# A change to a kernel

A Trainium2 kernel in raw Bass. Each change is traced through the code before it is run; then its result is given, and at the end why.

## The inputs

The reference program's inputs, by name, type and shape:

~~~text
x: float32 [32, 32, 512]
itok_Bx16_0_63: int32 [32, 16]
itok_B_207_1644: int32 [32]
itok_B_0_15: int32 [32]
condB_scale: float32 [32]
itok_Bx4096x4096_0_255: int32 [32, 512, 512]
condB_wscale: float32 [32]
itok_Bx4096_0_255: int32 [32, 512]
condB_bscale: float32 [32]
itok_B_3_7: int32 [32]
_lenS: int32 [32]
L0_cond_Wq: float32 [4096, 512]
L0_cond_Wk: float32 [1024, 512]
L0_cond_Wv: float32 [1024, 512]
L0_cond_Wo: float32 [512, 4096]
L0_cond_q_norm_w: float32 [128]
L0_cond_k_norm_w: float32 [128]
L0_cond_k_cache: float32 [64, 32, 8, 128]
L0_cond_v_cache: float32 [64, 32, 8, 128]
L1_cond_weights: float32 [16, 32, 32]
L2_cond_weight: float32 [512, 512]
L2_cond_bias: float32 [512]
L3_cond_A: float32 [8, 512, 16]
L3_cond_B: float32 [8, 16, 512]
~~~

## The kernel

This version passes the check below. Parts that the changes do not touch are left out, as marked.

~~~python
import numpy as np
import concourse.bass as bass
from concourse import mybir
from contextlib import ExitStack
F32 = mybir.dt.float32
I32 = mybir.dt.int32
BF16 = mybir.dt.bfloat16
ALU = mybir.AluOpType
ACT = mybir.ActivationFunctionType
AX = mybir.AxisListType
B, S, HID = 32, 32, 512
D, HQ, HK = 128, 32, 8
REP = HQ // HK
PAGES, PSIZE, NPP = 64, 32, 16
L = NPP * PSIZE
KEYS = L + S
P = 128
KC = HID // P
BT = P // S
TILES = B // BT
GH = 2
GROUPS = HK // GH
QH = GH * REP
ROUNDS = GROUPS * TILES
PAIRS = BT * GH
HALF = PAIRS // 2
CH = L // P
PCOLS = (CH + 1) * P
QKV = (QH + 2 * GH) * D
NORMED = QH + GH
CONDS, NAD, RANK = 16, 8, 16
SCALE = 1.0 / float(np.sqrt(D))
EPS = 1e-6
MASKED = -1e30
TWO_PI = 2.0 * np.pi
# ... lines 36 to 41 stand in the diff
    key_pos = np.concatenate([np.arange(L), np.full(S, -2.0 ** 31)]).astype(np.float32)
    inv_freq = (1.0 / np.float32(10000.0) ** (np.arange(0, D, 2, dtype=np.float32) / np.float32(D))).astype(np.float32)
    lane = np.arange(P)
    cols = np.zeros((P, 8), np.float32)
    cols[:, 0] = lane % S
    cols[:, 1] = lane // RANK
    cols[:, 2] = -0.5
    return {
        "c_ident": np.eye(P, dtype=np.float32),
        "c_key_pos": np.broadcast_to(key_pos, (P, KEYS)).copy(),
# ... lines 52 to 54 left out
def build(nc, t):
    ctx = ExitStack()
    with ctx:
        def sb(name, shape, dt=F32):
            return ctx.enter_context(nc.sbuf_tensor(name + "_sb", shape, dt))
        def sem(name):
            return ctx.enter_context(nc.semaphore(name))
        ident = sb("ident", [P, P])
        key_pos = sb("key_pos", [P, KEYS])
        cols = sb("cols", [P, 8])
        acc = sb("acc", [P, TILES, HID])
        wqkv = sb("wqkv", [P, KC, QKV])
        wo = sb("wo", [P, QH, HID])
        xT = sb("xT", [P, KC, P])
        qraw = sb("qraw", [P, NORMED, D])
        rope_a = sb("rope_a", [P, NORMED, D])
        rope_b = sb("rope_b", [P, NORMED, D])
# ... lines 72 to 80 left out
        kv = sb("kv", [P, BT, CH, 2 * GH * D])
# ... lines 82 to 89 left out
        oT = sb("oT", [P, QH, BT, S])
        page_rows = sb("page_rows", [P, GROUPS, B * CH], I32)
        rows_now = sb("rows_now", [P, BT, CH], I32)
        lens = sb("lens", [P, B])
        mask = sb("mask", [P, BT, KEYS], BF16)
        rope_c = sb("rope_c", [P, TILES, 2, D])
        rope_s = sb("rope_s", [P, TILES, 2, D])
        wT = sb("wT", [P, KC, HID])
        wq_in = sb("wq_in", [P, KC * HID], I32)
        dscale = sb("dscale", [P, B])
        small = sb("small", [P, 8, B])
        bias_row = sb("bias_row", [P, HID])
        psum = ctx.enter_context(nc.psum_tensor("psum", [P, 8 * 512], F32))
# ... lines 103 to 158 stand in the diff
                sp.wait_ge(s["v_sb"], m + 1)
                sp.sem_inc(s["sync_waits"], 1)
                sp.wait_ge(s["pv_done"], m * PAIRS)
# ... lines 162 to 181 stand in the diff
            sp.dma_start(aid_i[:], t["aid_rep"]).then_inc(s["tabs_in"], 16)
# ... lines 183 to 198 stand in the diff
                po.sem_inc(s["pool_waits"], 1)
                po.tensor_scalar(varr[:], ssq[:], 1.0 / D, EPS, ALU.mult, ALU.add).then_inc(s["var_done"], 1)
# ... lines 201 to 215 stand in the diff
                    po.sem_inc(s["pool_waits"], 1)
                    for c in range(CH):
# ... lines 218 to 228 stand in the diff
            cos_t = qrope[:, 4:8, :].rearrange("p h d -> p (h d)")
            act.wait_ge(s["angles"], 1)
            nc.scalar.activation(sin_t, sin_t, ACT.Sin)
            nc.scalar.activation(cos_t, cos_t, ACT.Sin).then_inc(s["achain"], 1)
            def take_proj(m, first=False):
# ... lines 234 to 241 stand in the diff
                nc.scalar.copy(qraw[:, QH:NORMED, :].rearrange("p h d -> p (h d)"), bank(MA, GH * D)).then_inc(s["raw_a"], 1)
                if not first:
                    act.wait_ge(s["vnew_in"], m * (16 * BT))
                nc.scalar.copy(v_nat[:], psum[:, 512 * MA + GH * D:512 * (MA + 1)]).then_inc(s["v_sb"], 1)
            def squares(m):
# ... lines 247 to 249 left out
                for h in range(NORMED):
                    ins = nc.scalar.activation(squared[:, h, :], qraw[:, h, :], ACT.Square, accum_out=ssq[:, h:h + 1])
                ins.then_inc(s["ssq_done"], 1)
            def take_queries(n):
                act.wait_ge(s["qt_psum"], 2 * n + 1)
                nc.scalar.copy(qT[:, 0].rearrange("p b (j s) -> p j b s", j=REP),
                               bank(MA).rearrange("p (j b s) -> p j b s", j=REP, b=BT)).then_inc(s["qt_sb_a"], 1)
                act.wait_ge(s["kn_psum"], n + 1)
                nc.scalar.copy(kT_new[:].rearrange("p h k -> p (h k)"), bank(MA, GH * P)).then_inc(s["kn_sb"], 1)
            def keys(n, i):
                act.wait_ge(s["kt_psum"], n * PAIRS + (i + 1))
                nc.scalar.copy(kT[:, i % 2, :], bank(KT)).then_inc(s["kt_sb"], 1)
# ... lines 262 to 266 left out
            def round_(n, last):
                for i in range(PAIRS + 2):
                    if i + 1 < PAIRS:
                        keys(n, i + 1)
                    if i < PAIRS:
                        act.wait_ge(s["s_done"], n * PAIRS + (i + 1))
# ... lines 273 to 283 stand in the diff
                if not last:
                    take_queries(n + 1)
                    keys(n + 1, 0)
                take_outputs(n, 1)
            def take_outputs(n, half):
                act.wait_ge(s["ot_psum"], 2 * n + (half + 1))
                nb = BT // 2
                nc.scalar.copy(oT[:, :, nb * half:nb * (half + 1), :].rearrange("p h b s -> p b h s"),
                               bank(MB).rearrange("p (b h s) -> p b h s", b=nb, h=QH)).then_inc(s["ot_sb"], 1)
# ... lines 293 to 303 stand in the diff
            def chained(ins):
# ... lines 305 to 318 stand in the diff
            HD = D // 2
            ang = rope_b[:, 0:4, :].rearrange("p h d -> p (h d)")
            turns = rope_b[:, 4:8, :].rearrange("p h d -> p (h d)")
            for i in range(TILES):
                chained(nc.vector.tensor_scalar(ang[:, HD * i:HD * (i + 1)], rope_a[:, 0, 0:HD], small[:, 6, i:i + 1], None, ALU.mult))
            for quarter, dst in ((0.0, qrope[:, 0:4, :]), (0.25, qrope[:, 4:8, :])):
                r = dst.rearrange("p h d -> p (h d)")
                chained(nc.vector.tensor_scalar(turns, ang, 1.0 / TWO_PI, quarter, ALU.mult, ALU.add))
                chained(nc.vector.tensor_scalar(turns, turns, ROUNDER, None, ALU.add))
                chained(nc.vector.tensor_scalar(turns, turns, -ROUNDER, None, ALU.add))
# ... lines 329 to 333 left out
                ins = nc.vector.tensor_scalar(r, r, PI_F, -PI_F, ALU.min, ALU.max)
                if not quarter:
                    chained(ins)
            ins.then_inc(s["angles"], 1)
            v.wait_ge(s["achain"], 1)
            sin_t = qrope[:, 0:4, :].rearrange("p h d -> p (h d)").rearrange("p (t d) -> p t d", t=TILES)
            cos_t = qrope[:, 4:8, :].rearrange("p h d -> p (h d)").rearrange("p (t d) -> p t d", t=TILES)
            for kind in range(2):
                w1 = rope_a[:, 1 + kind, 0:HD].unsqueeze(1).to_broadcast([P, TILES, HD])
                w2 = rope_a[:, 1 + kind, HD:D].unsqueeze(1).to_broadcast([P, TILES, HD])
                chained(nc.vector.tensor_tensor(rope_c[:, :, kind, 0:HD], cos_t, w1, ALU.mult))
# ... lines 345 to 360 stand in the diff
                    v.wait_ge(s["roped"], m)
                nc.vector.tensor_copy(qraw[:, REP:QH, :].rearrange("p h d -> p (h d)"), bank(MB)).then_inc(s["raw_v"], 1)
            def rotate(m, tile):
                v.wait_ge(s["raw_a"], 2 * m + 2)
                v.wait_ge(s["raw_v"], m + 1)
                v.wait_ge(s["ab_done"], m)
                for kind, lo, hi in ((0, 0, QH), (1, QH, NORMED)):
                    n_h = hi - lo
                    c = rope_c[:, tile, kind, :].rearrange("p a d -> p (a d)").unsqueeze(1).to_broadcast([P, n_h, D])
                    nc.vector.tensor_tensor(rope_a[:, lo:hi, :], qraw[:, lo:hi, :], c, ALU.mult)
                    for half in range(2):
                        other = 1 - half
                        sn = rope_s[:, tile, kind, HD * half:HD * (half + 1)].rearrange("p a d -> p (a d)").unsqueeze(1).to_broadcast([P, n_h, HD])
                        ins = nc.vector.tensor_tensor(rope_b[:, lo:hi, HD * half:HD * (half + 1)],
                                                      qraw[:, lo:hi, HD * other:HD * (other + 1)], sn, ALU.mult)
                ins.then_inc(s["roped"], 1)
            def add_halves(m):
                v.wait_ge(s["roped"], m + 1)
                nc.vector.tensor_tensor(rope_a[:], rope_a[:], rope_b[:], ALU.add).then_inc(s["rope_add"], 1)
            def normalise(m):
# ... lines 381 to 383 left out
                nc.vector.tensor_tensor(qrope[:], rope_a[:], rstd[:].unsqueeze(2).to_broadcast([P, NORMED, D]),
                                        ALU.mult).then_inc(s["ab_done"], 1)
            def take_queries(n):
                v.wait_ge(s["qt_psum"], 2 * n + 2)
                nc.vector.tensor_copy(qT[:, 1].rearrange("p b (j s) -> p j b s", j=REP),
                                      bank(MB).rearrange("p (j b s) -> p j b s", j=REP, b=BT)).then_inc(s["qt_sb_v"], 1)
# ... lines 390 to 402 stand in the diff
                            v.wait_ge(s["mask_done"], n * BT + (i // GH + 1))
                        if i >= 2:
                            v.wait_ge(s["p_sb"], n * PAIRS + (i - 1))
                        else:
                            v.wait_ge(s["p_sb"], n * PAIRS)
                        v.wait_ge(s["s_psum"], n * PAIRS + (i + 1))
                        v.sem_inc(s["vector_waits"], 1)
                        nc.vector.tensor_tensor_reduce(out=sc[:, i % 2, :], in0=psum[:, 512 * SC:512 * SC + KEYS],
                                                       in1=mask[:, i // GH, :], scale=-SCALE, scalar=3e38,
                                                       op0=ALU.add, op1=ALU.min,
                                                       accum_out=bias[:, i % 2:i % 2 + 1]).then_inc(s["s_done"], 1)
                    if 1 <= i <= PAIRS:
                        j = i - 1
                        if j >= 2:
                            v.wait_ge(s["pv_done"], n * PAIRS + (j - 1))
                        else:
                            v.wait_ge(s["pv_done"], n * PAIRS)
                        v.wait_ge(s["pt_psum"], n * PAIRS + (j + 1))
                        nc.vector.tensor_copy(pT[:, j % 2, :], psum[:, 512 * PT:512 * PT + PCOLS]).then_inc(s["pt_sb"], 1)
                    if not last and i >= 2 and i % GH == 0:
# ... lines 423 to 449 stand in the diff
                v.wait_ge(s["rows_v"], 2 * n + (half + 1))
                v.wait_ge(s["pv_done"], n * PAIRS + HALF * (half + 1))
# ... lines 452 to 503 stand in the diff
                    ins = mm(bank(MB if part == 1 else MA), xT[:, k, :], wqkv[:, k, 512 * part:512 * (part + 1)],
                             start=(k == 0), stop=(k == KC - 1))
                ins.then_inc(s["proj_psum"], 1)
            def keys(n, i):
                b, h = divmod(i, GH)
                if h == 0:
                    pe.wait_ge(s[f"kv_in{b}"], (n + 1) * (16 * CH))
                pe.wait_ge(s["kt_sb"], n * PAIRS + i)
                for c in range(CH):
                    ins = nc.tensor.transpose(bank(KT)[:, P * c:P * (c + 1)], kv[:, b, c, D * h:D * (h + 1)], ident[:])
                ins.then_inc(s["kt_psum"], 1)
            def queries(n, first=False):
                pe.wait_ge(s["ab_done"], n + 1)
                pe.wait_ge(s["v_sb"], n + 1)
                for j in range(REP):
                    ins = nc.tensor.transpose(bank(MA)[:, P * j:P * (j + 1)], qrope[:, j, :], ident[:])
                ins.then_inc(s["qt_psum"], 1)
                if not first:
                    pe.wait_ge(s["ot_sb"], 2 * n - 1)
                for j in range(REP):
                    ins = nc.tensor.transpose(bank(MB)[:, P * j:P * (j + 1)], qrope[:, REP + j, :], ident[:])
                ins.then_inc(s["qt_psum"], 1)
                pe.wait_ge(s["qt_sb_a"], n + 1)
# ... lines 527 to 538 stand in the diff
                    if i < PAIRS:
                        b, h = divmod(i, GH)
                        if i == 0:
                            pe.wait_ge(s["kn_sb"], n + 1)
                            pe.wait_ge(s["qt_sb_v"], n + 1)
                        pe.wait_ge(s["kt_sb"], n * PAIRS + (i + 1))
                        pe.wait_ge(s["s_done"], n * PAIRS + i)
                        mm(bank(SC), qT[:, h, b, :], kT[:, i % 2, :], start=True, stop=True)
                        mm(bank(SC + 1, S), qT[:, h, b, :], kT_new[:, h, S * b:S * (b + 1)],
                           start=True, stop=True).then_inc(s["s_psum"], 1)
                    if 1 <= i <= PAIRS:
                        j = i - 1
                        pe.wait_ge(s["p_sb"], n * PAIRS + (j + 1))
                        pe.wait_ge(s["pt_sb"], n * PAIRS + j)
                        for c in range(CH + 1):
                            ins = nc.tensor.transpose(psum[:, 512 * PT + P * c:512 * PT + P * (c + 1)],
                                                      probs[:, j % 2, P * c:P * (c + 1)], ident[:])
                        ins.then_inc(s["pt_psum"], 1)
                    if i >= 2:
                        j = i - 2
                        b, h = divmod(j, GH)
                        if j == 0:
                            pe.wait_ge(s["vnew_in"], (n + 1) * (16 * BT))
                        if j % HALF == 0:
                            pe.wait_ge(s["o_sb"], 2 * n + j // HALF)
                        pe.wait_ge(s["pt_sb"], n * PAIRS + (j + 1))
                        for c in range(CH + 1):
                            vals = kv[:, b, c, D * (GH + h):D * (GH + h + 1)] if c < CH else v_new[:, b, D * h:D * (h + 1)]
                            ins = mm(bank(O)[:, D * (j % HALF):D * (j % HALF + 1)], pT[:, j % 2, P * c:P * (c + 1)], vals,
                                     start=(c == 0), stop=(c == CH))
# ... lines 569 to 576 stand in the diff
                        outputs(n, 0)
                if not last:
# ... lines 579 to 589 stand in the diff
                if half and not last:
                    pe.wait_ge(s["qt_sb_v"], n + 2)
                elif half:
                    pe.wait_ge(s["ot_sb"], 2 * n + 1)
# ... lines 594 to 628 stand in the diff
           L2_cond_bias, L3_cond_A, L3_cond_B):
    import concourse.bacc as bacc
    from concourse.bass_utils import run_bass_kernel_spmd
    def rep(a, n=P):
        return np.broadcast_to(np.asarray(a).reshape(1, -1), (n, np.asarray(a).size))
    def by_row(a):
        a = np.asarray(a).reshape(TILES, BT, 1, -1)
        return np.broadcast_to(a, (TILES, BT, S, a.shape[-1])).reshape(TILES, P, -1).transpose(1, 0, 2)
    def weights(w, heads):
        w = np.asarray(w).reshape(GROUPS, heads // GROUPS * D, KC, P)
# ... lines 639 to 677 left out
~~~

## The check

Each version is built for the chip and then run in the instruction-level simulator with its race detector on. The run must end, and the outputs must be finite and agree with the reference within bounds. A version can fail by a data race, a semaphore race, a deadlock, NaN or inf, wrong values, a read of memory that it has not written, or a refusal by the build. The simulator fills memory that was never written with NaN and refuses most reads of bytes that still belong to an earlier tile.

## Change 1, to the kernel above

~~~diff
--- before.py
+++ after.py
@@ -36,6 +36,9 @@
 PI_1 = 6.28125
 PI_2 = float(np.float32(np.round((TWO_PI - PI_1) * 2.0 ** 22) / 2.0 ** 22))
 PI_3 = float(TWO_PI - PI_1 - PI_2)
+WAVE = 4
+WAVES = TILES // WAVE
+TAIL_STEPS = 3 + BT + 2 + KC
 ROUNDER = 1.5 * 2.0 ** 23
 PI_F = 3.1415925
 def constants():
@@ -103,56 +106,62 @@
         def bank(b, n=512):
             return psum[:, 512 * b:512 * b + n]
         SC, PT, KT, O, MA, MB = 0, 2, 4, 5, 6, 7
-        names = """consts_in params_in tabs_in xt_in w_in wo_in vnew_in wq_loaded
+        names = """consts_in params_in big_in rows_ready tabs_in xt_in w_in w1_in w2_in wo_in vnew_in wq_loaded
             pool_waits vector_waits sync_waits kv_in0 kv_in1 kv_in2 kv_in3 kv_used0 kv_used1 kv_used2 kv_used3 zeroed rows_now_in0 rows_now_in1 rows_now_in2 rows_now_in3 mix_in rows_v angles
             kt_psum kt_sb s_psum s_done p_sb pt_psum pt_sb pv_done o_sb ot_psum ot_sb
             qt_psum qt_sb_a qt_sb_v kn_psum kn_sb proj_psum raw_a raw_v v_sb
             sq_done ssq_done rstd_done ab_done roped rope_add mask_done lens_now_in var_done
-            wo_psum acc_done dw_now dw_done chain pchain achain tables
-            bq_psum cond_in l1_in bd_done f_cp f_x2p f_x2s f_x3p f_x3s f_x3tp f_x3ts f_bxp f_bxs f_yp f_out out_dma bias_done wdone tail_p""".split()
+            wo_psum acc_done dw_now dw_done chain achain
+            bq_psum cond_in l1_in f_cp f_x2p f_x2s f_x3p f_x3s f_x3tp f_x3ts f_bxp f_bxs f_yp f_out out_dma bias_done wdone tail_p""".split()
         s = {n: sem(n) for n in names}
-        x1_now = qraw[:, 0:4, :].rearrange("p h d -> p (h d)")
-        x2T = qraw[:, 4:8, :]
-        x3 = rope_a[:, 0:4, :].rearrange("p h d -> p (h d)")
-        x3T = rope_a[:, 4:8, :]
-        y = rope_b[:, 0:4, :].rearrange("p h d -> p (h d)")
-        bx = rope_b[:, 4, :]
-        mix = rope_b[:, 6, :]
+        bcol = sb("bcol", [P, 8])
+        mix_all = sb("mix_all", [P, TILES, S])
+        cond_i = sb("cond_i", [P, TILES], I32)
+        mix_rows = sb("mix_rows", [P, TILES], I32)
+        aid_i = sb("aid_i", [P, B * S], I32)
+        x1_now, x2T, x3, x3T = (kv[:, j] for j in range(4))
+        x2T = x2T.rearrange("p t (k n) -> p t k n", k=KC)
+        x3T = x3T.rearrange("p t (k n) -> p t k n", k=KC)
+        y = wo[:, 0:WAVE, :]
+        bx = wo[:, WAVE, :].rearrange("p (t n) -> p t n", t=WAVE)
+        mix = aid_i[:].bitcast(F32).rearrange("p (t n) -> p t n", t=TILES)
         bT = wqkv[:, 0, 0:KC * P].rearrange("p (k r) -> p k r", k=KC)
         aT = wqkv[:, 1, 0:HID]
         adapter = wqkv[:, 2, 0:B * S]
         bq_i = wqkv[0:B, 3, 0:HID].bitcast(I32)
         bq_f = wqkv[0:B, 3, HID:2 * HID]
         wb = wqkv[0:B, 3, 2 * HID:2 * HID + P]
-        bcol = sb("bcol", [P, 8])
-        mix_all = sb("mix_all", [P, TILES, S])
-        cond_i = sb("cond_i", [P, TILES], I32)
-        mix_rows = sb("mix_rows", [P, TILES], I32)
-        aid_i = sb("aid_i", [P, B * S], I32)
         block = ctx.enter_context(nc.Block())
         @block.sync
         def _(sp):
-            sp.dma_start(ident[:], t["c_ident"]).then_inc(s["consts_in"], 16)
-            sp.dma_start(key_pos[:], t["c_key_pos"]).then_inc(s["consts_in"], 16)
-            sp.dma_start(cols[:], t["c_cols"]).then_inc(s["consts_in"], 16)
+            sp.dma_start(cols[:], t["c_cols"]).then_inc(s["params_in"], 16)
             sp.dma_start(kT[:, 0, 0:B * CH].bitcast(I32), t["tbl_rep"]).then_inc(s["params_in"], 16)
             sp.dma_start(small[:, 0, :].bitcast(I32), t["len_rep"]).then_inc(s["params_in"], 16)
             sp.dma_start(small[:, 1, 0:TILES].bitcast(I32), t["pos_rep"]).then_inc(s["params_in"], 16)
             sp.dma_start(cond_i[:], t["cond_rep"]).then_inc(s["params_in"], 16)
-            sp.dma_start(small[:, 2, :], t["scale_rep"]).then_inc(s["params_in"], 16)
-            sp.dma_start(small[:, 3, :], t["wscale_rep"]).then_inc(s["params_in"], 16)
-            sp.dma_start(small[:, 4, :].bitcast(I32), t["zp_rep"]).then_inc(s["params_in"], 16)
             sp.dma_start(rope_a[:, 0, 0:D // 2], t["c_inv_freq"]).then_inc(s["params_in"], 16)
             sp.dma_start(rope_a[:, 1, :], t["q_norm_rep"]).then_inc(s["params_in"], 16)
             sp.dma_start(rope_a[:, 2, :], t["k_norm_rep"]).then_inc(s["params_in"], 16)
-            sp.dma_start(acc[:], t["x_nat"]).then_inc(s["params_in"], 16)
-            sp.dma_start(wT[:], t["weightT"]).then_inc(s["params_in"], 16)
-            sp.dma_start(bias_row[:], t["bias_rep"]).then_inc(s["params_in"], 16)
-            sp.wait_ge(s["tables"], 1)
+            sp.dma_start(xT[:], t["xT"][0]).then_inc(s["xt_in"], 16)
+            for part in range(3):
+                cs = slice(512 * part, 512 * (part + 1))
+                sp.dma_start(wqkv[:, :, cs], t["wqkv"][0][:, :, cs]).then_inc(s[("w_in", "w1_in", "w2_in")[part]], 16)
+            sp.dma_start(ident[:], t["c_ident"]).then_inc(s["consts_in"], 16)
+            sp.dma_start(key_pos[:], t["c_key_pos"]).then_inc(s["big_in"], 16)
+            sp.dma_start(small[:, 2, :], t["scale_rep"]).then_inc(s["big_in"], 16)
+            sp.dma_start(small[:, 3, :], t["wscale_rep"]).then_inc(s["big_in"], 16)
+            sp.dma_start(small[:, 4, :].bitcast(I32), t["zp_rep"]).then_inc(s["big_in"], 16)
+            sp.dma_start(wT[:], t["weightT"]).then_inc(s["big_in"], 16)
+            sp.dma_start(bias_row[:], t["bias_rep"]).then_inc(s["big_in"], 16)
+            sp.dma_start(acc[:], t["x_nat"]).then_inc(s["big_in"], 16)
+            sp.dma_start(wo[:], t["wo"][0]).then_inc(s["wo_in"], 16)
+            sp.wait_ge(s["zeroed"], 2)
             def load_round(m, i):
                 sp.wait_ge(s["proj_psum"], m * 3)
                 sp.sem_inc(s["sync_waits"], 1)
                 sp.dma_start(xT[:], t["xT"][bass.ds(i, 1)].rearrange("a p k n -> p (a k) n")).then_inc(s["xt_in"], 16)
+                deltas_and_values(m - 1)
+            def deltas_and_values(m):
                 sp.wait_ge(s["dw_done"], m)
                 sp.sem_inc(s["sync_waits"], 1)
                 sp.dma_start(wq_in[:], t["wq"][bass.ds(m, 1)].rearrange("a p n -> (a p) n")).then_inc(s["wq_loaded"], 16)
@@ -162,20 +171,22 @@
                 sp.sem_inc(s["sync_waits"], 1)
                 for b in range(BT):
                     sp.dma_start(v_new[0:S, b, :], v_nat[S * b:S * (b + 1), :]).then_inc(s["vnew_in"], 16)
-            with sp.Fori(0, GROUPS) as g:
+            with sp.Fori(1, TILES) as i:
+                load_round(i, i)
+            with sp.Fori(1, GROUPS) as g:
                 sp.wait_ge(s["proj_psum"], g * (3 * TILES))
                 sp.sem_inc(s["sync_waits"], 1)
                 sp.dma_start(wqkv[:], t["wqkv"][bass.ds(g, 1)].rearrange("a p k n -> p (a k) n")).then_inc(s["w_in"], 16)
-                sp.wait_ge(s["w_in"], (g + 1) * 16)
+                sp.wait_ge(s["w_in"], g * 16 + 16)
                 sp.sem_inc(s["sync_waits"], 1)
                 load_round(g * TILES, 0)
+                load_round(g * TILES + 1, 1)
                 sp.wait_ge(s["wo_psum"], g * TILES)
                 sp.sem_inc(s["sync_waits"], 1)
                 sp.dma_start(wo[:], t["wo"][bass.ds(g, 1)].rearrange("a p h n -> p (a h) n")).then_inc(s["wo_in"], 16)
-                sp.wait_ge(s["wo_in"], (g + 1) * 16)
-                sp.sem_inc(s["sync_waits"], 1)
-                with sp.Fori(1, TILES) as i:
+                with sp.Fori(2, TILES) as i:
                     load_round(g * TILES + i, i)
+            deltas_and_values(ROUNDS - 1)
             sp.wait_ge(s["proj_psum"], 3 * ROUNDS)
             sp.dma_start(bT, t["B_all"]).then_inc(s["tabs_in"], 16)
             sp.dma_start(aT, t["A_all"]).then_inc(s["tabs_in"], 16)
@@ -183,16 +194,17 @@
             sp.dma_start(bq_i, t["bq"]).then_inc(s["tabs_in"], 16)
             sp.dma_start(bcol[0:B, 0:1], t["scale_col"]).then_inc(s["tabs_in"], 16)
             sp.dma_start(bcol[0:B, 1:2], t["bscale_col"]).then_inc(s["tabs_in"], 16)
-            with sp.Fori(0, TILES) as i:
-                sp.wait_ge(s["f_out"], i + 1)
-                sp.sem_inc(s["sync_waits"], 1)
-                sp.dma_start(t["out"][bass.ds(i, 1)].rearrange("a p n -> (a p) n"), y).then_inc(s["out_dma"], 16)
+            with sp.Fori(0, WAVES) as w:
+                for j in range(WAVE):
+                    sp.wait_ge(s["f_out"], w * WAVE + (j + 1))
+                    sp.sem_inc(s["sync_waits"], 1)
+                    sp.dma_start(t["out"][bass.ds(w * WAVE + j, 1)].rearrange("a p n -> (a p) n"), y[:, j, :]).then_inc(s["out_dma"], 16)
             sp.wait_ge(s["out_dma"], 16 * TILES)
         @block.gpsimd
         def _(po):
             po.memset(probs[:], 0.0).then_inc(s["zeroed"], 1)
             po.memset(v_new[:], 0.0).then_inc(s["zeroed"], 1)
-            po.wait_ge(s["tables"], 1)
+            po.wait_ge(s["rows_ready"], 1)
             rows = page_rows[:].rearrange("p g c -> p (g c)")
             def inverse_root(m1):
                 po.wait_ge(s["ssq_done"], m1)
@@ -201,15 +213,11 @@
                 po.wait_ge(s["var_done"], m1)
                 po.sem_inc(s["pool_waits"], 1)
                 po.tensor_tensor(rstd[:], varr[:], cols[:, 2:3].to_broadcast([P, NORMED]), ALU.pow).then_inc(s["rstd_done"], 1)
-            for i in range(TILES):
-                po.indirect_dma_start(out=mix_all[:, i, :], out_offset=None, in_=t["mix"],
-                                      in_offset=bass.IndirectOffsetOnAxis(ap=mix_rows[:, i:i + 1], axis=0)
-                                      ).then_inc(s["mix_in"], 16)
-            inverse_root(1)
-            def round_(n, last):
+            def gather(n, first=False):
                 for b in range(BT):
-                    po.wait_ge(s[f"kv_used{b}"], n - 1)
-                    po.sem_inc(s["pool_waits"], 1)
+                    if not first:
+                        po.wait_ge(s[f"kv_used{b}"], n - 1)
+                        po.sem_inc(s["pool_waits"], 1)
                     po.tensor_copy(rows_now[:, b, :], rows[:, bass.ds((n - 1) * (BT * CH) + b * CH, CH)]
                                    ).then_inc(s[f"rows_now_in{b}"], 1)
                     po.wait_ge(s[f"rows_now_in{b}"], n)
@@ -218,11 +226,17 @@
                         po.indirect_dma_start(out=kv[:, b, c, :], out_offset=None, in_=t["kv"],
                                               in_offset=bass.IndirectOffsetOnAxis(ap=rows_now[:, b, c:c + 1], axis=0)
                                               ).then_inc(s[f"kv_in{b}"], 16)
-                if not last:
-                    inverse_root(n + 1)
-            with po.Fori(1, ROUNDS) as n:
-                round_(n, False)
-            round_(ROUNDS, True)
+            gather(1, True)
+            for i in range(TILES):
+                po.indirect_dma_start(out=mix_all[:, i, :], out_offset=None, in_=t["mix"],
+                                      in_offset=bass.IndirectOffsetOnAxis(ap=mix_rows[:, i:i + 1], axis=0)
+                                      ).then_inc(s["mix_in"], 16)
+            inverse_root(1)
+            inverse_root(2)
+            with po.Fori(2, ROUNDS) as n:
+                gather(n)
+                inverse_root(n + 1)
+            gather(ROUNDS)
         @block.scalar
         def _(act):
             sin_t = qrope[:, 0:4, :].rearrange("p h d -> p (h d)")
@@ -234,8 +248,6 @@
                 act.wait_ge(s["proj_psum"], 3 * m + 1)
                 if not first:
                     act.wait_ge(s["roped"], m)
-                else:
-                    act.wait_ge(s["tables"], 1)
                 nc.scalar.copy(qraw[:, 0:REP, :].rearrange("p h d -> p (h d)"), bank(MA)).then_inc(s["raw_a"], 1)
             def take_kv(m, first=False):
                 act.wait_ge(s["proj_psum"], 3 * m + 3)
@@ -273,11 +285,11 @@
                         act.wait_ge(s["pt_psum"], n * PAIRS + (i - 1 if i >= 2 else 0))
                         nc.scalar.activation(probs[:, i % 2, 0:KEYS], sc[:, i % 2, :], ACT.Exp, bias=bias[:, i % 2:i % 2 + 1],
                                              scale=-1.0, accum_out=sums[:, i:i + 1]).then_inc(s["p_sb"], 1)
-                    if i == 0 and not last:
+                    if i == 1 and not last:
                         take_proj(n + 1)
-                    if i == 2 and not last:
+                    if i == 3 and not last:
                         take_kv(n + 1)
-                    if i == 3 and not last:
+                    if i == 4 and not last:
                         squares(n + 1)
                     if i == 6:
                         take_outputs(n, 0)
@@ -293,11 +305,18 @@
             with act.Fori(0, ROUNDS - 1) as n:
                 round_(n, False)
             round_(ROUNDS - 1, True)
-            with act.Fori(0, TILES) as i:
-                act.wait_ge(s["f_x2p"], i + 1)
-                nc.scalar.copy(x2T.rearrange("p k n -> p (k n)"), bank(0)).then_inc(s["f_x2s"], 1)
-                act.wait_ge(s["f_x3tp"], i + 1)
-                nc.scalar.copy(x3T.rearrange("p k n -> p (k n)"), bank(2)).then_inc(s["f_x3ts"], 1)
+            act.wait_ge(s["pv_done"], ROUNDS * PAIRS)
+            with act.Fori(0, WAVES) as w:
+                act.wait_ge(s["acc_done"], w + (ROUNDS - WAVES + 1))
+                act.wait_ge(s["f_x2p"], w * WAVE)
+                for j in range(WAVE):
+                    nc.scalar.copy(x1_now[:, j, :], acc[:, bass.ds(w * WAVE + j, 1), :].rearrange("p a n -> p (a n)")).then_inc(s["f_cp"], 1)
+                for j in range(WAVE):
+                    act.wait_ge(s["f_x2p"], w * WAVE + (j + 1))
+                    nc.scalar.copy(x2T[:, j].rearrange("p k n -> p (k n)"), bank(j % 2)).then_inc(s["f_x2s"], 1)
+                for j in range(WAVE):
+                    act.wait_ge(s["f_x3tp"], w * WAVE + (j + 1))
+                    nc.scalar.copy(x3T[:, j].rearrange("p k n -> p (k n)"), bank(4 + j % 2)).then_inc(s["f_x3ts"], 1)
         @block.vector
         def _(v):
             link = [0]
@@ -305,14 +324,16 @@
                 link[0] += 1
                 ins.then_inc(s["chain"], 1)
                 v.wait_ge(s["chain"], link[0])
-            v.wait_ge(s["consts_in"], 16 * 3)
-            v.wait_ge(s["params_in"], 16 * 13)
+            v.wait_ge(s["params_in"], 16 * 8)
             tbl = kT[:, 0, 0:B * CH].bitcast(I32)
             row_f = kT[:, 1, 0:B * CH]
             chained(nc.vector.tensor_scalar(row_f, tbl, float(PSIZE), cols[:, 0:1], ALU.mult, ALU.add))
             for g in range(GROUPS):
                 chained(nc.vector.tensor_scalar(page_rows[:, g, :], row_f, float(g * PAGES * PSIZE), None, ALU.add))
-            chained(nc.vector.tensor_copy(lens[:], small[:, 0, :].bitcast(I32)))
+            chained(nc.vector.tensor_copy(small[:, 5, 0:TILES], cond_i[:]))
+            chained(nc.vector.tensor_scalar(mix_rows[:], small[:, 5, 0:TILES], float(S), cols[:, 0:1], ALU.mult, ALU.add))
+            nc.vector.tensor_copy(lens[:], small[:, 0, :].bitcast(I32)).then_inc(s["rows_ready"], 1)
+            v.wait_ge(s["rows_ready"], 1)
             pos_i = small[:, 1, 0:TILES].bitcast(I32)
             chained(nc.vector.tensor_copy(small[:, 5, 0:TILES], pos_i))
             chained(nc.vector.tensor_scalar(small[:, 6, 0:TILES], small[:, 5, 0:TILES], cols[:, 0:1], None, ALU.add))
@@ -345,16 +366,14 @@
                 chained(nc.vector.tensor_tensor(rope_c[:, :, kind, HD:D], cos_t, w2, ALU.mult))
                 chained(nc.vector.scalar_tensor_tensor(rope_s[:, :, kind, 0:HD], sin_t, -1.0, w2, ALU.mult, ALU.mult))
                 chained(nc.vector.tensor_tensor(rope_s[:, :, kind, HD:D], sin_t, w1, ALU.mult))
-            chained(nc.vector.tensor_tensor(dscale[:], small[:, 2, :], small[:, 3, :], ALU.mult))
-            chained(nc.vector.tensor_copy(small[:, 5, :], small[:, 4, :].bitcast(I32)))
-            chained(nc.vector.tensor_tensor(small[:, 6, :], small[:, 5, :], small[:, 2, :], ALU.mult))
-            chained(nc.vector.tensor_reduce(small[:, 7, 0:1], small[:, 6, :], AX.X, ALU.add))
-            chained(nc.vector.tensor_scalar(wT[:], wT[:], small[:, 7, 0:1], None, ALU.add))
-            chained(nc.vector.tensor_scalar(bias_row[:], bias_row[:], small[:, 7, 0:1], None, ALU.add))
-            chained(nc.vector.tensor_copy(small[:, 5, 0:TILES], cond_i[:]))
-            chained(nc.vector.tensor_scalar(mix_rows[:], small[:, 5, 0:TILES], float(S), cols[:, 0:1], ALU.mult, ALU.add))
-            v.wait_ge(s["zeroed"], 2)
-            v.memset(small[:, 0, 0:1], 0.0).then_inc(s["tables"], 1)
+            def delta_scales():
+                v.wait_ge(s["big_in"], 16 * 7)
+                chained(nc.vector.tensor_tensor(dscale[:], small[:, 2, :], small[:, 3, :], ALU.mult))
+                chained(nc.vector.tensor_copy(small[:, 5, :], small[:, 4, :].bitcast(I32)))
+                chained(nc.vector.tensor_tensor(small[:, 6, :], small[:, 5, :], small[:, 2, :], ALU.mult))
+                chained(nc.vector.tensor_reduce(small[:, 7, 0:1], small[:, 6, :], AX.X, ALU.add))
+                chained(nc.vector.tensor_scalar(wT[:], wT[:], small[:, 7, 0:1], None, ALU.add))
+                chained(nc.vector.tensor_scalar(bias_row[:], bias_row[:], small[:, 7, 0:1], None, ALU.add))
             def take_proj(m, first=False):
                 v.wait_ge(s["proj_psum"], 3 * m + 2)
                 if not first:
@@ -390,13 +409,18 @@
             def set_mask(b, batch):
                 nc.vector.tensor_scalar(mask[:, b, :], key_pos[:], lens[:, batch], MASKED, ALU.is_ge, ALU.mult).then_inc(s["mask_done"], 1)
             take_proj(0, True)
+            rotate(0, slice(0, 1))
+            add_halves(0)
+            v.wait_ge(s["big_in"], 16 * 7)
             for b in range(BT):
                 set_mask(b, slice(b, b + 1))
-            rotate(0, slice(0, 1))
-            add_halves(0)
             normalise(0)
             take_queries(0)
-            def round_(n, next_tile, last):
+            def add_output(n):
+                v.wait_ge(s["wo_psum"], n + 1)
+                a = acc[:, bass.ds(n % TILES, 1), :].rearrange("p a n -> p (a n)")
+                nc.vector.tensor_tensor(a, bank(MB), a, ALU.add).then_inc(s["acc_done"], 1)
+            def round_(n, next_tile, last, first=False):
                 for i in range(PAIRS + 2):
                     if i < PAIRS:
                         if i % GH == 0:
@@ -423,27 +447,30 @@
                         b = i // GH - 1
                         set_mask(b, bass.ds((n + 1) % TILES * BT + b, 1))
                     if i == 0:
-                        v.wait_ge(s["dw_done"], n)
+                        if first:
+                            delta_scales()
+                        else:
+                            v.wait_ge(s["dw_done"], n)
                         v.wait_ge(s["wq_loaded"], 16 * (n + 1))
                         wflat = wT[:].rearrange("p k n -> p (k n)")
-                        nc.vector.scalar_tensor_tensor(wflat, wq_in[:], dscale[:, bass.ds(n, 1)] if not last else dscale[:, n:n + 1], wflat, ALU.mult, ALU.add).then_inc(s["dw_done"], 1)
-                    if i == 2 and not last:
+                        nc.vector.scalar_tensor_tensor(wflat, wq_in[:], dscale[:, bass.ds(n, 1)], wflat, ALU.mult, ALU.add).then_inc(s["dw_done"], 1)
+                        if not first:
+                            add_output(n - 1)
+                    if i == 3 and not last:
                         take_proj(n + 1)
-                    if i == 3 and not last:
+                    if i == 4 and not last:
                         rotate(n + 1, next_tile)
-                    if i == 4 and not last:
+                    if i == 5 and not last:
                         add_halves(n + 1)
                     if i == 5:
                         outputs(n, 0)
-                    if i == 6 and not last:
+                    if i == 7 and not last:
                         normalise(n + 1)
+                    if i == 3 and last:
+                        prepare_tail()
                 outputs(n, 1)
                 if not last:
                     take_queries(n + 1)
-                v.wait_ge(s["wo_psum"], n + 1)
-                tile = bass.ds(n % TILES, 1) if last is not True else slice(TILES - 1, TILES)
-                a = acc[:, tile, :].rearrange("p a n -> p (a n)")
-                nc.vector.tensor_tensor(a, bank(MA), a, ALU.add).then_inc(s["acc_done"], 1)
             def outputs(n, half):
                 v.wait_ge(s["p_sb"], n * PAIRS + HALF * (half + 1))
                 nc.vector.reciprocal(inv[:, HALF * half:HALF * (half + 1)], sums[:, HALF * half:HALF * (half + 1)]).then_inc(s["rows_v"], 1)
@@ -452,52 +479,57 @@
                 nc.vector.tensor_tensor(o_nat[:], bank(O).rearrange("p (i d) -> p i d", i=HALF),
                                         inv[:, HALF * half:HALF * (half + 1)].unsqueeze(2).to_broadcast([P, HALF, D]),
                                         ALU.mult).then_inc(s["o_sb"], 1)
-            with v.Fori(0, ROUNDS - 1) as n:
+            prepared = [0]
+            def prepare(ins):
+                prepared[0] += 1
+                ins.then_inc(s["tail_p"], 1)
+                v.wait_ge(s["tail_p"], prepared[0])
+            def prepare_tail():
+                v.wait_ge(s["tabs_in"], 16 * 6)
+                prepare(nc.vector.tensor_copy(adapter, aid_i[:]))
+                prepare(nc.vector.tensor_scalar(adapter, adapter, cols[:, 1:2], None, ALU.is_equal))
+                v.wait_ge(s["mix_in"], 16 * TILES)
+                prepare(nc.vector.tensor_copy(mix, ident[:].unsqueeze(1).to_broadcast([P, TILES, P])))
+                for b in range(BT):
+                    r = slice(S * b, S * (b + 1))
+                    prepare(nc.vector.tensor_tensor(mix[r, :, S * b:S * (b + 1)], mix_all[r],
+                                                    ident[r, S * b:S * (b + 1)].unsqueeze(1).to_broadcast([S, TILES, S]), ALU.add))
+                prepare(nc.vector.tensor_copy(bq_f, bq_i))
+                prepare(nc.vector.tensor_tensor(bcol[0:B, 3:4], bcol[0:B, 0:1], bcol[0:B, 1:2], ALU.mult))
+                nc.vector.tensor_copy(wb, bcol[0:B, 3:4].to_broadcast([B, P])).then_inc(s["wdone"], 1)
+            round_(0, slice(1, 2), False, True)
+            with v.Fori(1, ROUNDS - 1) as n:
                 round_(n, bass.ds((n + 1) % TILES, 1), False)
             round_(ROUNDS - 1, None, True)
-            link[0] = 0
-            def tail(ins):
-                link[0] += 1
-                ins.then_inc(s["tail_p"], 1)
-                v.wait_ge(s["tail_p"], link[0])
-            v.wait_ge(s["tabs_in"], 16 * 6)
-            tail(nc.vector.tensor_copy(adapter, aid_i[:]))
-            tail(nc.vector.tensor_scalar(adapter, adapter, cols[:, 1:2], None, ALU.is_equal))
-            tail(nc.vector.tensor_copy(bq_f, bq_i))
-            tail(nc.vector.tensor_tensor(bcol[0:B, 3:4], bcol[0:B, 0:1], bcol[0:B, 1:2], ALU.mult))
-            nc.vector.tensor_copy(wb, bcol[0:B, 3:4].to_broadcast([B, P])).then_inc(s["wdone"], 1)
+            for k in range(KC):
+                prepare(nc.vector.tensor_tensor(wT[:, k, P * k:P * (k + 1)], wT[:, k, P * k:P * (k + 1)], ident[:], ALU.add))
+            add_output(ROUNDS - 1)
             v.wait_ge(s["bq_psum"], 1)
-            tail(nc.vector.tensor_tensor(bias_row[:], bank(5), bias_row[:], ALU.add))
-            for k in range(KC):
-                tail(nc.vector.tensor_tensor(wT[:, k, P * k:P * (k + 1)], wT[:, k, P * k:P * (k + 1)], ident[:], ALU.add))
-            v.wait_ge(s["mix_in"], 16 * TILES)
-            with v.Fori(0, TILES) as i:
-                v.wait_ge(s["f_x2p"], i)
-                v.tensor_copy(x1_now, acc[:, bass.ds(i, 1), :].rearrange("p a n -> p (a n)")).then_inc(s["f_cp"], 1)
-                nc.vector.tensor_copy(mix, ident[:]).then_inc(s["bd_done"], 1)
-                v.wait_ge(s["bd_done"], i * (BT + 1) + 1)
-                for b in range(BT):
-                    r = slice(S * b, S * (b + 1))
-                    nc.vector.tensor_tensor(mix[r, S * b:S * (b + 1)], ident[r, S * b:S * (b + 1)], mix_all[r, bass.ds(i, 1), :].rearrange("p a c -> p (a c)"), ALU.add).then_inc(s["bd_done"], 1)
-                v.wait_ge(s["f_x3p"], i + 1)
-                nc.vector.tensor_tensor(x3, bank(1), bias_row[:], ALU.add).then_inc(s["f_x3s"], 1)
-                v.wait_ge(s["f_bxp"], i + 1)
-                nc.vector.tensor_tensor(bx, bank(3, P), adapter[:, bass.ds(i * P, P)], ALU.mult).then_inc(s["f_bxs"], 1)
-                v.wait_ge(s["f_x3s"], i + 1)
-                v.wait_ge(s["f_yp"], i + 1)
-                v.wait_ge(s["out_dma"], 16 * i)
-                nc.vector.tensor_tensor(y, bank(4), x3, ALU.add).then_inc(s["f_out"], 1)
+            prepare(nc.vector.tensor_tensor(bias_row[:], bank(5), bias_row[:], ALU.add))
+            with v.Fori(0, WAVES) as w:
+                for j in range(WAVE):
+                    v.wait_ge(s["f_x3p"], w * WAVE + (j + 1))
+                    nc.vector.tensor_tensor(x3[:, j, :], bank(2 + j % 2), bias_row[:], ALU.add).then_inc(s["f_x3s"], 1)
+                for j in range(WAVE):
+                    v.wait_ge(s["f_bxp"], w * WAVE + (j + 1))
+                    nc.vector.tensor_tensor(bx[:, j, :], bank(6)[:, P * j:P * (j + 1)], adapter[:, bass.ds((w * WAVE + j) * P, P)],
+                                            ALU.mult).then_inc(s["f_bxs"], 1)
+                v.wait_ge(s["f_x3s"], (w + 1) * WAVE)
+                v.wait_ge(s["out_dma"], w * (16 * WAVE))
+                for j in range(WAVE):
+                    v.wait_ge(s["f_yp"], w * WAVE + (j + 1))
+                    nc.vector.tensor_tensor(y[:, j, :], bank(7 - j % 2), x3[:, j, :], ALU.add).then_inc(s["f_out"], 1)
         @block.tensor
         def _(pe):
             mm = nc.tensor.matmul
-            def project(m, part, first=False):
+            def project(m, part, first=False, second=False):
+                if first:
+                    pe.wait_ge(s[("w_in", "w1_in", "w2_in")[part]], 16)
                 if part == 0:
                     pe.wait_ge(s["xt_in"], 16 * (m + 1))
-                    if not first:
+                elif part == 1:
+                    if not (first or second):
                         pe.wait_ge(s["acc_done"], m - 1)
-                elif part == 1:
-                    if not first:
-                        pe.wait_ge(s["ot_sb"], 2 * (m - 1))
                 else:
                     pe.wait_ge(s["raw_a"], 2 * m + 1)
                 for k in range(KC):
@@ -527,12 +559,12 @@
                 for h in range(GH):
                     ins = nc.tensor.transpose(bank(MA)[:, P * h:P * (h + 1)], qrope[:, QH + h, :], ident[:])
                 ins.then_inc(s["kn_psum"], 1)
-            pe.wait_ge(s["consts_in"], 16 * 3)
             for part in range(3):
                 project(0, part, True)
+            pe.wait_ge(s["consts_in"], 16)
             queries(0, True)
             keys(0, 0)
-            def round_(n, last):
+            def round_(n, last, first=False):
                 for i in range(PAIRS + 2):
                     if i + 1 < PAIRS:
                         keys(n, i + 1)
@@ -569,8 +601,10 @@
                             if h == GH - 1 and c == CH - 1:
                                 ins.then_inc(s[f"kv_used{b}"], 1)
                         ins.then_inc(s["pv_done"], 1)
-                    if i in (0, 1, 2) and not last:
-                        project(n + 1, i)
+                    if i == 0 and not first:
+                        output_projection(n - 1)
+                    if i in (1, 2, 3) and not last:
+                        project(n + 1, i - 1, False) if not first else project(1, i - 1, False, True)
                     if i == 6:
                         if not last:
                             pe.wait_ge(s["raw_v"], n + 2)
@@ -579,11 +613,11 @@
                     queries(n + 1)
                     keys(n + 1, 0)
                 outputs(n, 1, last)
+            def output_projection(n):
                 pe.wait_ge(s["ot_sb"], 2 * n + 2)
-                if not last:
-                    pe.wait_ge(s["kn_sb"], n + 2)
+                pe.wait_ge(s["wo_in"], (n // TILES + 1) * 16)
                 for h in range(QH):
-                    ins = mm(bank(MA), oT[:, h].rearrange("p b s -> p (b s)"), wo[:, h, :], start=(h == 0), stop=(h == QH - 1))
+                    ins = mm(bank(MB), oT[:, h].rearrange("p b s -> p (b s)"), wo[:, h, :], start=(h == 0), stop=(h == QH - 1))
                 ins.then_inc(s["wo_psum"], 1)
             def outputs(n, half, last=False):
                 pe.wait_ge(s["o_sb"], 2 * n + (half + 1))
@@ -594,35 +628,51 @@
                 for j in range(HALF):
                     ins = nc.tensor.transpose(bank(MB)[:, P * j:P * (j + 1)], o_nat[:, j, :], ident[:])
                 ins.then_inc(s["ot_psum"], 1)
-            with pe.Fori(0, ROUNDS - 1) as n:
+            round_(0, False, True)
+            with pe.Fori(1, ROUNDS - 1) as n:
                 round_(n, False)
             round_(ROUNDS - 1, True)
+            output_projection(ROUNDS - 1)
             pe.wait_ge(s["wdone"], 1)
+            pe.wait_ge(s["pt_sb"], ROUNDS * PAIRS)
+            pe.wait_ge(s["o_sb"], 2 * ROUNDS)
             mm(bank(5), wb, bq_f, start=True, stop=True).then_inc(s["bq_psum"], 1)
-            pe.wait_ge(s["tail_p"], 5 + KC)
-            with pe.Fori(0, TILES) as i:
-                pe.wait_ge(s["f_cp"], i + 1)
-                pe.wait_ge(s["bd_done"], (i + 1) * (BT + 1))
-                pe.wait_ge(s["f_x2s"], i)
-                for k in range(KC):
-                    ins = mm(bank(0)[:, P * k:P * (k + 1)], x1_now[:, P * k:P * (k + 1)], mix, start=True, stop=True)
-                ins.then_inc(s["f_x2p"], 1)
-                pe.wait_ge(s["f_x2s"], i + 1)
-                for k in range(KC):
-                    ins = mm(bank(1), x2T[:, k, :], wT[:, k, :], start=(k == 0), stop=(k == KC - 1))
-                ins.then_inc(s["f_x3p"], 1)
-                pe.wait_ge(s["f_x3s"], i + 1)
-                pe.wait_ge(s["f_x3ts"], i)
-                for k in range(KC):
-                    ins = nc.tensor.transpose(bank(2)[:, P * k:P * (k + 1)], x3[:, P * k:P * (k + 1)], ident[:])
-                ins.then_inc(s["f_x3tp"], 1)
-                pe.wait_ge(s["f_x3ts"], i + 1)
-                for k in range(KC):
-                    ins = mm(bank(3, P), bT[:, k, :], x3T[:, k, :], start=(k == 0), stop=(k == KC - 1))
-                ins.then_inc(s["f_bxp"], 1)
-                pe.wait_ge(s["f_bxs"], i + 1)
-                pe.wait_ge(s["f_out"], i)
-                mm(bank(4), bx, aT, start=True, stop=True).then_inc(s["f_yp"], 1)
+            with pe.Fori(0, WAVES) as w:
+                for j in range(WAVE):
+                    pe.wait_ge(s["f_cp"], w * WAVE + (j + 1))
+                    if j >= 2:
+                        pe.wait_ge(s["f_x2s"], w * WAVE + (j - 1))
+                    for k in range(KC):
+                        ins = mm(bank(j % 2)[:, P * k:P * (k + 1)], x1_now[:, j, P * k:P * (k + 1)],
+                                 mix[:, bass.ds(w * WAVE + j, 1), :].rearrange("p a n -> p (a n)"), start=True, stop=True)
+                    ins.then_inc(s["f_x2p"], 1)
+                pe.wait_ge(s["tail_p"], TAIL_STEPS)
+                for j in range(WAVE):
+                    pe.wait_ge(s["f_x2s"], w * WAVE + (j + 1))
+                    if j >= 2:
+                        pe.wait_ge(s["f_x3s"], w * WAVE + (j - 1))
+                    for k in range(KC):
+                        ins = mm(bank(2 + j % 2), x2T[:, j, k, :], wT[:, k, :], start=(k == 0), stop=(k == KC - 1))
+                    ins.then_inc(s["f_x3p"], 1)
+                for j in range(WAVE):
+                    pe.wait_ge(s["f_x3s"], w * WAVE + (j + 1))
+                    if j >= 2:
+                        pe.wait_ge(s["f_x3ts"], w * WAVE + (j - 1))
+                    for k in range(KC):
+                        ins = nc.tensor.transpose(bank(4 + j % 2)[:, P * k:P * (k + 1)], x3[:, j, P * k:P * (k + 1)], ident[:])
+                    ins.then_inc(s["f_x3tp"], 1)
+                for j in range(WAVE):
+                    pe.wait_ge(s["f_x3ts"], w * WAVE + (j + 1))
+                    if j == 0:
+                        pe.wait_ge(s["f_out"], w * WAVE)
+                    for k in range(KC):
+                        ins = mm(bank(6)[:, P * j:P * (j + 1)], bT[:, k, :], x3T[:, j, k, :], start=(k == 0), stop=(k == KC - 1))
+                    ins.then_inc(s["f_bxp"], 1)
+                for j in range(WAVE):
+                    pe.wait_ge(s["f_bxs"], w * WAVE + (1 if j == 0 else WAVE))
+                    if j >= 2:
+                        pe.wait_ge(s["f_out"], w * WAVE + (j - 1))
+                    mm(bank(7 - j % 2), bx[:, j, :], aT, start=True, stop=True).then_inc(s["f_yp"], 1)
 def kernel(x, itok_Bx16_0_63, itok_B_207_1644, itok_B_0_15, condB_scale, itok_Bx4096x4096_0_255, condB_wscale,
            itok_Bx4096_0_255, condB_bscale, itok_B_3_7, _lenS, L0_cond_Wq, L0_cond_Wk, L0_cond_Wv, L0_cond_Wo,
            L0_cond_q_norm_w, L0_cond_k_norm_w, L0_cond_k_cache, L0_cond_v_cache, L1_cond_weights, L2_cond_weight,
~~~

### Trace

1. Hunks in order.
- Adds `WAVE = 4`, `WAVES = 2`, `TAIL_STEPS = 13`.
- Adds semaphores `big_in rows_ready w1_in w2_in`, drops `tables bd_done pchain`. Tail views move into `kv`, `wo` and `aid_i` (`mix`). The sync prologue is regrouped, and `load_round` ends with `deltas_and_values(m - 1)`.
- Sync loops: group 0 is peeled, `wo` loads after round g·8+1, the `wo_in` wait is removed.
- Output DMAs go in waves; Pool waits on `rows_ready`.
- Pool: `gather` and `inverse_root` reordered.
- ACT: the `tables` wait is removed, steps shift by one, the tail runs in waves.
- DVE: prologue split, `delta_scales`, `add_output` on `MB`, `prepare_tail`, wave tail.
- PE: `project` waits, `output_projection` on `MB`, wave tail on banks 0 to 7.

2. Prologue counts. `params_in`: cols, tbl, len, pos, cond, inv_freq, q_norm, k_norm = 8, matching `16 * 8`. `big_in`: key_pos, scale, wscale, zp, wT, bias_row, acc = 7, matching `16 * 7`. Both waits take the full count. `consts_in` is one DMA, waited at 16 before the first transpose. `w_in`, `w1_in`, `w2_in` each carry one DMA in group 0; for g = 1, `w_in` reaches 32 = `g * 16 + 16`. All agree.

3. Removed `tables` wait, ACT `take_proj(0, first=True)`. It writes `qraw`; the printed DVE prologue touches `kT`, `small`, `rope_a`, `rope_b`, `qrope` and other tensors, but not `qraw`. ACT `keys(0, 0)` writes `kT[:, 0]` over `tbl`, after PE waited on `ab_done` 1, which DVE posts after the prologue. Lines 329 to 333 are left out. The memsets of `probs` and `v_new`: sync waits `zeroed` 2 before any `vnew` DMA, and Exp follows `kv_in`, whose index copy is later on Pool than both memsets.

4. `deltas_and_values(m)`: waits `dw_done >= m`, loads `wq[m]`, waits `v_sb >= m + 1` and `pv_done >= m * PAIRS`, sends 4 DMAs. ACT `take_kv(m)` waits `vnew_in >= 64m`, met by call m−1. PE round n waits `64(n+1)`, met by call n. Call n+1 cannot start before `pv_done >= 8(n+1)` and `v_sb >= n+2`, so no later increments fill either count. Is `load_round(m)` stuck? For m = 2: `proj_psum >= 6` comes at i = 3 of PE round 0; `xT[2]` is needed in round 1. `deltas(1)` waits for the end of round 0 and supplies `wq_loaded` 32 to DVE round 1 at i = 0. No cycle.

5. Group change, g = 1. `wqkv` is overwritten after `proj_psum >= 24`; `xT` for round 8 is issued after the `w_in` wait, so `xt_in >= 144` covers the weights. `wo[1]` is issued after `wo_psum >= 8`, that is after `output_projection(7)` in round 8; `output_projection(8)` waits `wo_in >= (8 // 8 + 1) * 16 = 32`. `load_round(9)` needs only `proj_psum >= 27` (round 7) and `pv_done >= 64`. Closed by those waits.

6. Bank `MB` through one round n. `outputs(n-1, 1)` writes, ACT reads (`ot_sb` 2n); `output_projection(n-1)` waits `2(n-1)+2 = 2n`. DVE `add_output(n-1)` reads after `wo_psum >= n` and raises `acc_done` to n. `project(n+1, 1)` waits `acc_done >= m - 1 = n`. In round 0, `project(1, 1, second)` follows the i = 0 wait `qt_sb_v >= 1`. `outputs(n, 0)` waits `raw_v >= n + 2`. In the last round there is no such wait: `outputs(31, 0)` waits `o_sb` 63, posted by a DVE instruction later than `add_output(30)`. `MA`: `project(n+1, 0)` at i = 1 follows `kn_sb >= n + 1`; `queries` waits `v_sb`.

7. Pool order: `gather(1)`, roots 1 and 2, `gather(2)`, root 3. Root 2 needs `squares(1)` in round 0, which of that Pool order needs only `gather(1)` and root 1. `gather(n)` waits `kv_used >= n - 1`, posted in round n−2; root n+1 feeds `normalise(n)` in round n−1 at i = 7. The last `gather(32)` serves round 31. No deadlock.

8. `tail_p`: adapter 2, `mix` copy 1, four adds, `bq_f`, `bcol` = 9; then KC = 4 and `bias_row` make 14. `TAIL_STEPS = 3 + 4 + 2 + 4 = 13` is the last `wT` add, which is what the `wT` matmuls need; `bias_row` is read only by DVE after `prepare` waits 14. The count is resolved. `mix` overwrites `aid_i` after the chained adapter copy; `wdone` orders it before PE. In the adds both SBUF inputs start at partition `S * b`. The adapter writes into `wqkv` follow `tabs_in`, itself after `proj_psum >= 96`.

9. ACT tail: `acc_done >= w + 31`. For w = 0, tiles 0 to 3 were last updated at `acc_done` 25 to 28; for w = 1 the value 32 covers tile 7. `x1_now` in `kv` follows `pv_done >= 256`. For w = 1, `f_x2p >= 4` frees `x1_now`. `bank(5)` for `bq`: waits `o_sb >= 64`; it is next written by the j = 1 transpose after `f_x3s >= 2`, later than the bias read. Banks 0 to 3 in wave 1 are freed by `f_x2s >= 4` and `f_x3s >= 4` waited in wave 0.

10. Bank 6 in the tail: is it written while being read? PE: for j, `pe.wait_ge(s["f_x3ts"], w * WAVE + (j + 1))`, then four matmuls into `bank(6)[:, P * j:P * (j + 1)]`, then `f_bxp`. DVE: `v.wait_ge(s["f_bxp"], w * WAVE + (j + 1))`, then reads the same columns of `bank(6)`. For w = 0: after j = 0, `f_bxp` = 1 and DVE reads bank 6 columns 0:128, all 128 partitions. PE j = 1 waits only `f_x3ts >= 2` and writes columns 128:256 of that bank. `f_x3ts` 2 comes from ACT and was needed earlier (transpose j = 3 waits `f_x3ts >= 2`), so it says nothing about the DVE read. The first `f_bxs` wait on PE comes after all four groups. The Trainium skill, "PSUM — Partial Sum Buffer", states that a TensorE write and a VectorE read of one bank and quadrant collide even at different columns, and that PSUM must be guarded by bank. The old code used bank 3 once per tile, with `f_bxs` waited before the next write. Here reads j = 0, 1, 2 are unordered with writes j+1 onward: a bank conflict in both waves.

11. The rest of the tail. The `y` matmul j = 1 into bank 6 waits `f_bxs >= 4`; j = 2, 3 wait `f_out` 1, 2; wave 1 waits `f_out >= 4` before bank 6. `y` and `bx` in `wo` follow `add_output(31)` on DVE. `y` in wave 1 waits `out_dma >= 64`, exactly the four DMAs issued, since DMA 5 needs `f_out` 5. SBUF allocations are unchanged in size. The rounds' `bank(O)`: PV j = 4 waits `o_sb >= 2n + 1`, so that bank is guarded whole.

12. Weighing. The counts, the round pipeline and the group change close on printed waits. Whether the builder takes `n // TILES` on a loop value, the Trainium skill does not say. The one open fault is step 10: PE writes to bank 6 have no order against DVE reads of neighbouring columns of bank 6, on every run. The forecast is a data race, a PSUM bank conflict in the first tail wave.

Verdict before the run: it fails with a data race (chance of passing: 22 in 100).

### Result

The version failed with a data race.

~~~text
PsumBankConflict: PSUM bank conflict (core 0): DVE READ(psum) and the earlier PE WRITE(psum) both use PSUM bank 6, partitions 0-31, and nothing orders them: the earlier instruction is PE instruction #5375 and engine DVE is only synchronized with PE instructions through #5365.
Prior Instruction I-2352 :  PE Matmult out=[dt.float32@psum_set+3456:[[4096, 128], [1, 128]]] in=[dt.float32@kv_sb_set+7808:[[8192, 128], [1, 128]], dt.float32@wqkv_sb_set+128:[[6144, 128], [1, 128]]] start_tensor_calc=False stop_tensor_calc=False tile_size=(128, 128) tile_position=(0, 0) 
Current Instruction I-1396 : DVE TensorTensor out=[dt.float32@wo_sb_set+2048:[[4096, 128], [1, 128]]] in=[dt.float32@psum_set+3072:[[4096, 128], [1, 128]], dt.float32@wqkv_sb_set:R[DVE_tmp_1403][[6144, 128], [1, 128]]] op=AluOpType.mult  update:S[f_bxs]++1
~~~

## Trying a fix

Step 10 found it. DVE's read at `psum` 3072 is bank 6, j = 0; PE #5375 writes 3456, j = 3, k = 1. DVE is synchronized only through #5365, four groups' first `f_bxp`. DVE must wait for the wave's four groups; `f_bxs` already guards the later reuse.

~~~diff
--- before.py
+++ after.py
@@ -512,5 +512,5 @@
                     nc.vector.tensor_tensor(x3[:, j, :], bank(2 + j % 2), bias_row[:], ALU.add).then_inc(s["f_x3s"], 1)
                 for j in range(WAVE):
-                    v.wait_ge(s["f_bxp"], w * WAVE + (j + 1))
+                    v.wait_ge(s["f_bxp"], (w + 1) * WAVE)
                     nc.vector.tensor_tensor(bx[:, j, :], bank(6)[:, P * j:P * (j + 1)], adapter[:, bass.ds((w * WAVE + j) * P, P)],
                                             ALU.mult).then_inc(s["f_bxs"], 1)
~~~

DVE now reads bank 6 only after all four writes. PE's next write there, `y` at j = 1, waits for four `f_bxs` of the wave, and the next wave waits for `f_out`. No cycle arises: the four groups wait on `f_x3ts` from ACT and on the previous wave's `f_out`. The remaining risk is wrong values or a race in the unrun second wave; its other bank and buffer waits close on recount. Chance of passing: 86 in 100.

The patched version passed the check.

The check passed, which bears out the cause and clears both waves in the simulator; the patched version was not run on a chip. The patch cures the fault: no write to bank 6 by PE remains open when DVE reads it. It gives up the overlap of DVE's first three multiplies with PE's later groups. The other place to mend is PE, with a wait for `f_bxs >= w * WAVE + j` before group j.

## Why change 1 failed

The rule comes from the Trainium skill, "PSUM — Partial Sum Buffer": a TensorE write and a VectorE read of one bank and quadrant collide even at disjoint columns. In the original kernel `bank(3, P)` held one result, and PE waited on `f_bxs` before writing it again. By that page a chip is harmed when the accesses overlap: status 1004 and wrong reads (not run).

The trace in hindsight. The forecast was right, and step 10 decided it with the real cause. The failing run stopped at its first conflict, so one in the second wave follows from the code only.

Step 5 is false in "`load_round(9)` needs only `proj_psum >= 27` (round 7) and `pv_done >= 64`": through `deltas_and_values(8)` it also waits on `dw_done >= 8` and `v_sb >= 9`, both met by the end of round 7. Step 4 is false in "Call n+1 cannot start before": that call first waits for `dw_done` and loads `wq`, and only its four `v_new` DMAs wait for the two counts named there, which is enough for `vnew_in`.

The doubt in step 12 is settled: the build took `n // TILES`. Step 3 left lines 329 to 333 unchecked. The patched version passed, so the first fault hid no second one.

To carry over. When a change packs several matmul results into column slices of one PSUM bank, check that no VectorE or ScalarE access to one slice can run while TensorE still writes another slice on the same quadrants; a semaphore per slice does not order them.
